# A change to a kernel

A Trainium2 kernel in raw Bass. Each change is traced through the code before it is run; then its result is given, and at the end why.

## The inputs

From the reference program:

~~~python
kernel_name = 'mk_adaln_ffn_d1_seqx_r4_737d5c'
~~~

The reference program's inputs, by name, type and shape:

~~~text
x: float32 [8, 256, 512]
cond_2048: float32 [8, 512]
L0_cond_W_emb: float32 [512, 1024]
L0_cond_b_emb: float32 [1024]
L0_cond_g_norm: float32 [512]
L0_cond_W_qkv: float32 [512, 1536]
L0_cond_g_q: float32 [32]
L0_cond_g_k: float32 [32]
L0_cond_W_out: float32 [512, 512]
L0_ffn_down_w: float32 [512, 256]
L0_ffn_down_b: float32 [256]
L0_ffn_up_w: float32 [256, 512]
L0_ffn_up_b: float32 [512]
L0_ffn_router_w: float32 [512, 8]
L0_ffn_router_b: float32 [8]
L0_ffn_shared_w1: float32 [256, 256]
L0_ffn_shared_b1: float32 [256]
L0_ffn_shared_w2: float32 [256, 256]
L0_ffn_shared_b2: float32 [256]
L0_ffn_core_w: float32 [512, 512]
L0_ffn_core_b: float32 [512]
L0_ffn_e0_w1: float32 [256, 256]
L0_ffn_e0_b1: float32 [256]
L0_ffn_e0_w2: float32 [256, 256]
L0_ffn_e0_b2: float32 [256]
L0_ffn_e1_w1: float32 [256, 512]
L0_ffn_e1_b1: float32 [512]
L0_ffn_e1_w2: float32 [512, 256]
L0_ffn_e1_b2: float32 [256]
L0_ffn_e2_w1: float32 [256, 768]
L0_ffn_e2_b1: float32 [768]
L0_ffn_e2_w2: float32 [768, 256]
L0_ffn_e2_b2: float32 [256]
L0_ffn_e3_w1: float32 [256, 1024]
L0_ffn_e3_b1: float32 [1024]
L0_ffn_e3_w2: float32 [1024, 256]
L0_ffn_e3_b2: float32 [256]
L0_ffn_e4_w1: float32 [256, 256]
L0_ffn_e4_b1: float32 [256]
L0_ffn_e4_w2: float32 [256, 256]
L0_ffn_e4_b2: float32 [256]
L0_ffn_e5_w1: float32 [256, 512]
L0_ffn_e5_b1: float32 [512]
L0_ffn_e5_w2: float32 [512, 256]
L0_ffn_e5_b2: float32 [256]
L0_ffn_e6_w1: float32 [256, 768]
L0_ffn_e6_b1: float32 [768]
L0_ffn_e6_w2: float32 [768, 256]
L0_ffn_e6_b2: float32 [256]
L0_ffn_e7_w1: float32 [256, 1024]
L0_ffn_e7_b1: float32 [1024]
L0_ffn_e7_w2: float32 [1024, 256]
L0_ffn_e7_b2: float32 [256]
~~~

## The kernel

This version passes the check below. Parts that the changes do not touch are left out, as marked.

~~~python
from contextlib import ExitStack
import concourse.bass as bass
from concourse import mybir
ALU = mybir.AluOpType
ACT = mybir.ActivationFunctionType
AX = mybir.AxisListType
F32 = mybir.dt.float32
F32R = mybir.dt.float32r
BF16 = mybir.dt.bfloat16
I32 = mybir.dt.int32
U32 = mybir.dt.uint32
P = 128
HID = [256, 512, 768, 1024, 256, 512, 768, 1024]
HEADS = 16
EPS = 1e-6
COST_LAMBDA = 1e-7
SHARED_SCALE = 0.1
class Sem:
    def __init__(self, sem):
        self.sem, self.count = sem, 0
    def inc(self, ins, by=1):
        ins.then_inc(self.sem, by)
        self.count += by
        return self.count
def adaln_moe_program(nc, a, out):
    x, cond = a["x"], a["cond"]
    NB, SEQ, D = x.shape
    L = a["up_w"].shape[0]
    E = len(HID)
    NT = NB * SEQ // P
    TB = SEQ // P
    KC = D // P
    LC = L // P
    DH = D // HEADS
    HG = 4
    LAG = 6
    NG = HEADS // HG
    BLK = 256
    HB = BLK // P
    NBK = [h // BLK for h in HID]
    B0 = [sum(NBK[:e]) for e in range(E + 1)]
    NEB = B0[E]
    MAXB = max(NBK)
    ST = 2 * P
    REGION = NB * SEQ + ST + 1
    FRONT = NB // 2
    MAXT = 2 * NB * SEQ // ST + E
    RING = 12
    UNIT = 512
    VW = DH + 1
    PVW = 96
    QW = 3 * DH
# ... lines 53 to 55 left out
    slots_dram = nc.dram_tensor("slots_scratch", [E * REGION, L], F32).ap()
    y_dram = nc.dram_tensor("y_scratch", [(MAXT + 1) * ST, L], F32).ap()
    ght_dram = nc.dram_tensor("ght_scratch", [P, NB, 2, LC * SEQ], F32).ap()
    NHALF = 2 * (NEB + 2)
    split_dram = nc.dram_tensor("split_scratch", [P, NHALF, 2, UNIT], F32).ap()
    with ExitStack() as top:
        def sbt(name, shape, dt=F32, ctx=top):
            return ctx.enter_context(nc.sbuf_tensor(name, shape, dt))
        def sem(name):
            return top.enter_context(nc.semaphore(name))
        bank = {n: top.enter_context(nc.psum_tensor("ps_" + n, [P, 512], F32))
# ... lines 67 to 79 left out
        KX = 2 * E + 1
        b1_col = sbt("b1_col", [P, NEB * HB])
        sb1_col = sbt("sb1_col", [P, HB])
        before = sbt("before", [P, P], BF16)
# ... lines 84 to 88 left out
        EARLY = 6
        SHARED_SLOT = EARLY - 1
        early = sbt("early", [P, EARLY * 4 * LC * BLK], F32R)
        ring_early = early[:].rearrange("p (r w s n) -> p r w s n", r=EARLY, w=2, s=2)
        d_misc, d_ws, d_early, d_we = sem("d_misc"), sem("d_ws"), sem("d_early"), [sem(f"d_we{e}") for e in range(E)]
        MISC = 2
        QB = 2
        xt_or_ght = sbt("xt_or_ght", [P, 2 * KC * SEQ], F32R)
        d_gh = [sem("d_gh0"), sem("d_gh1")]
        def load_gh(eng, buf, q):
            for s in range(2):
                eng.dma_start(buf[:, s, :].rearrange("p (b n) -> p b n", b=QB).bitcast(F32),
                              ght_dram[:, q * QB:(q + 1) * QB, s, :]).then_inc(d_gh[q % 2], 16)
        ght_early = xt_or_ght[:].rearrange("p (s n) -> p s n", s=2)
        def load_slot(eng, ring_slot, k, done):
            eng.dma_start(ring_slot.rearrange("p w s n -> p (w s n)").bitcast(F32),
                          split_dram[:, 2 * k + 2:2 * k + 4, :, :].rearrange("p w s n -> p (w s n)")).then_inc(done, 16)
        def expert_of(k):
            return next(e for e in range(E) if B0[e] <= k < B0[e + 1])
        v_step = Sem(sem("v_step"))
        v_chosen, e_rank, v_slot, d_slots = sem("v_chosen"), sem("e_rank"), sem("v_slot"), sem("d_slots")
        def ranks(pe, b, to):
            pe.wait_ge(v_chosen, b + 1)
            for t in range(TB):
                o = to[:, t * E:(t + 1) * E]
                pe.matmul(o, before[:], chosen[:, t, :], start=True, stop=False)
                mm = pe.matmul(o, ones[:], chosen_sum[:, t, :], start=False, stop=True)
            mm.then_inc(e_rank, 1)
        def place(dve, b, ranks_at):
            def step(ins):
                dve.wait_ge(v_step.sem, v_step.inc(ins))
# ... lines 120 to 128 left out
        def scatter(pool, b):
            pool.wait_ge(v_slot, b + 1)
            for t in range(TB):
                for k in range(2):
                    i = b * TB + t
                    pool.indirect_dma_start(
                        out=slots_dram, out_offset=bass.IndirectOffsetOnAxis(ap=slot_idx[:, k, i:i + 1], axis=0),
                        in_=gh_tok[:, t, :], in_offset=None, bounds_check=E * REGION - 1,
                        oob_is_err=True).then_inc(d_slots, 16)
        with ExitStack() as ph:
            def sb(name, shape, dt=F32):
                return sbt(name, shape, dt, ph)
            def pair(name, shape):
                return sb(name + "_hi", shape, F32R), sb(name + "_lo", shape, F32R)
            w_qkv = [early[:, i * KC * 3 * D:(i + 1) * KC * 3 * D].rearrange("p (c n) -> p c n", c=KC) for i in range(2)]
            assert 2 * KC * 3 * D == EARLY * 4 * LC * BLK
            w_out = pair("w_out", [P, KC, D])
            w_core = pair("w_core", [P, KC, D])
            LE = L + E
# ... lines 148 to 195 left out
            def stack_free(eng, b, h):
                eng.wait_ge(v_Tlo, NG * b + h // HG + 1)
                if h >= 8:
                    eng.wait_ge(e_ST, HEADS * b + h - 8 + 1)
                elif b >= 1:
                    eng.wait_ge(e_ST, HEADS * b)
                    if h >= HG:
                        eng.wait_ge(e_down, TB * b)
            def by_feature(g, part):
                pieces = group_T[:, g % 2, :].rearrange("p (i n) -> p i n", i=4)
                return pieces[:, 0:4:3, :] if part else pieces[:, 1:3, :]
            def stack_of(h):
                return stacks[0:QW, h % 8, :]
# ... lines 209 to 239 left out
            HALF_STEPS = [(10, 13)] + [(1, 3, 5, 8, 10, 13, 15)] * (NB - 2) + [()]
            ZERO_STEPS = (0, 3, 6, 9, 12)
            ZEROS = len(ZERO_STEPS) + 1
# ... lines 243 to 247 left out
            def x_split(b):
                return 2 * (KC + b)
            def half_buf(u):
                return passage[:, 2 * (u % 2):2 * (u % 2) + 2, :]
            def wait_halves(eng, b):
                n = sum(len(steps) for steps in HALF_STEPS[:b + 1])
                if HALF_STEPS[b]:
                    eng.wait_ge(d_split[0], 16 * ((n + 1) // 2))
                    eng.wait_ge(d_split[1], 16 * (n // 2))
# ... lines 257 to 264 left out
            NPART = len(parts)
            T_STEPS = tuple(HG * (g - 1) for g in range(2, NG))
            down_bank = b_a[0], b_pv
            def chunk_bank(b, n):
                return (b_mm, b_pv, b_t[0], b_a[0], b_s[0], b_s[1])[n] if b == 0 else b_mm
            def stage_of(n):
                return stage[n]
            W_QKV_PARTS, W_OUT_PARTS, W_CORE_PARTS, W_DOWN_PARTS = KC, KC + 1, KC + 2, KC + 3
            block = ph.enter_context(nc.Block())
            SMALL = 2
            ROWS = 4
            P_IDENT, P_ZEROS, P_CONSTS, P_VONES, P_EYE = 2, 3, 7, 9, 9 + KC
            E_CONDT, E_ADA, E_ADAT = 1, 1 + KC, 2 + KC
            V_CONDT, V_AFFINE, V_GAINS = 1, 2, 3
            @block.sync
            def _(sp):
                def load_emb(c):
                    sp.dma_start(emb_stage[c], a["w_emb"].rearrange("(c p) n -> p c n", p=P)[:, c, :]).then_inc(d_wemb[c], 16)
                def load_small():
                    sp.dma_start(bemb_col[:], a["b_emb"]).then_inc(d_small, 16)
                    sp.dma_start(gnorm_col[:], a["g_norm"]).then_inc(d_small, 16)
                def load_rows():
                    sp.dma_start(gqk[:], a["g_q"].partition_broadcast(P)).then_inc(d_rows, 16)
                    sp.dma_start(gk_b[:], a["g_k"].partition_broadcast(P)).then_inc(d_rows, 16)
                    sp.dma_start(down_bias[:], a["down_b"].partition_broadcast(P)).then_inc(d_rows, 16)
                    sp.dma_start(router_bias[:], a["router_b"].partition_broadcast(P)).then_inc(d_rows, 16)
                def load_part(n):
                    src, _, size = parts[n]
                    if n >= KC:
                        sp.wait_ge(v_wsplit.sem, (1, 3, 4)[n - KC])
                    dst = stage_of(n)[:, 0:size]
                    if len(src.shape) == 3:
                        dst = dst.rearrange("p (c n) -> p c n", c=KC)
                    sp.dma_start(dst, src).then_inc(d_w[n % KC], 16)
                def load_x(b):
                    sp.dma_start(resid[:, b * TB:(b + 1) * TB, :], xt_dram[:, b * TB:(b + 1) * TB, :]).then_inc(d_x[b % 4], 16)
# ... lines 301 to 316 left out
                def load_half(u):
                    if u >= 2:
                        sp.wait_ge(p_half, u - 1)
                    sp.dma_start(half_src[:, u % 2, :], halves[u]).then_inc(d_half[u % 2], 16)
                def store_half(u):
                    sp.wait_ge(p_half, u + 1)
                    sp.dma_start(split_dram[:, u, :, :], half_buf(u).bitcast(F32)).then_inc(d_split[u % 2], 16)
                def build_stack(b, h):
                    stack_free(sp, b, h)
                    g, j = h // HG, h % HG
                    pieces = group_T[j * DH:(j + 1) * DH, g % 2, :].rearrange("p (i n) -> p i n", i=4).bitcast(F32)
                    for r in range(2):
                        sp.dma_start(stacks[r * DH:(r + 1) * DH, h % 8, :].rearrange("p (a n) -> p a n", a=2).bitcast(F32),
                                     pieces[:, r:r + 3:2, :]).then_inc(d_stack[h % 8], 16)
                def store_ght(b):
                    sp.wait_ge(v_ghT, b + 1)
                    sp.dma_start(ght_dram[:, b, :, :], half_split[:].bitcast(F32)).then_inc(d_ght, 16)
# ... lines 334 to 340 left out
                def fill_zeros(i):
                    n = (MAXT + 1) * ST // P // len(ZERO_STEPS)
                    assert n * P * len(ZERO_STEPS) == (MAXT + 1) * ST
                    sp.dma_start(y_dram.rearrange("(n p) d -> p n d", p=P)[:, i * n:(i + 1) * n, :],
                                 gh_tok[:, 0, :].unsqueeze(1).to_broadcast([P, n, L])).then_inc(d_yzero, 16)
                def fill_zero_rows():
                    sp.dma_start(slots_dram.rearrange("(e r) d -> e r d", r=REGION)[:, 0, :], gh_tok[0:E, 0, :]).then_inc(d_yzero, 16)
                for h in range(2 * HG):
                    build_stack(0, h)
                for b in range(NB):
                    for s in range(HEADS + LAG):
# ... lines 352 to 367 left out
                        if b == NB - 1 and s == HEADS - 2:
# ... lines 369 to 372 left out
                            load_slot(sp, ring_early[:, SHARED_SLOT], -1, d_ws)
                            for k in range(EARLY - 1):
                                load_slot(sp, ring_early[:, k], k, d_early)
                    if b + 1 < NB:
# ... lines 377 to 399 left out
                def bias(i):
                    pool.tensor_tensor(resid[:, i, :], resid[:, i, :], bias_out[:, 0, :], ALU.add).then_inc(p_bias, 1)
                def between(b, n):
                    if n == 0 and b == 0:
                        pool.wait_ge(d_bias, 32)
                        pool.tensor_tensor(bias_out[:, 0, :], bias_out[:, 0, :], bias_out[:, 1, :], ALU.add).then_inc(p_bias, 1)
                        pool.wait_ge(p_bias, 1)
                    if n < TB:
                        pool.wait_ge(v_xs, TB * (b + 1))
                        pool.wait_ge(a_ssx, TB * (b + 1))
                        bias(b * TB + n)
# ... lines 411 to 427 left out
                def half_lo(u):
                    pool.wait_ge(a_half, u + 1)
                    pool.tensor_tensor(half_buf(u)[:, 1, :], half_src[:, u % 2, :], half_buf(u)[:, 0, :].bitcast(F32),
                                       ALU.subtract).then_inc(p_half, 1)
# ... lines 432 to 445 left out
                def row_squares(b):
                    act.wait_ge(d_x[b % 4], 16 * (b // 4 + 1))
                    for t in range(TB):
                        i = b * TB + t
                        if i >= 2:
                            act.wait_ge(a_ssx, i - 1)
                        act.activation(junk[:, i % 2, :], resid[:, i, :], ACT.Square,
                                       accum_out=ssx[:, i:i + 1]).then_inc(a_ssx, 1)
                def split_hi(n):
                    act.wait_ge(d_w[n % KC], 16 * (n // KC + 1))
                    if n == W_QKV_PARTS:
                        act.wait_ge(p_const, P_EYE)
                    _, (hi, _), size = parts[n]
                    a_wsplit.inc(act.activation(hi, stage_of(n)[:, 0:size], ACT.Copy))
                def x_affine(b):
                    for c in range(KC):
                        src = (b_t[1], b_a[1])[c // 2][:, (c % 2) * SEQ:(c % 2 + 1) * SEQ]
                        if c % 2 == 0:
                            act.wait_ge(e_xT, 2 * b + c // 2 + 1)
                        if c == 0:
                            act.wait_ge(e_xT, 2 * b + 2)
                        act.activation(xs[:, c * SEQ:(c + 1) * SEQ], src, ACT.Identity,
                                       bias=aff_shift[:, c, b:b + 1], scale=aff_scale[:, c, b:b + 1]).then_inc(a_xaff, 1)
                def select_heads(b):
                    if b >= 1:
                        act.wait_ge(e_core, TB * b)
                    r0 = 1 if b >= 1 else 0
                    act.activation(stacks[QW:QW + HG, r0 * HG:2 * HG, SEQ:2 * SEQ].rearrange("p (r j) n -> p r j n", j=HG),
                                   ident[QW:QW + HG, QW:QW + HG].unsqueeze(1).unsqueeze(3).to_broadcast([HG, 2 - r0, HG, SEQ]),
                                   ACT.Copy).then_inc(a_sel, 1)
                def copy_chunk(b, n):
                    act.wait_ge(e_qkv, 6 * b + n + 1)
                    src = chunk_bank(b, n)
                    if n < 4:
                        act.activation(qkraw[:, b % 2, n, :], src[:], ACT.Copy).then_inc(a_mm, 1)
                    else:
                        act.activation(v_tok[:, n - 4, :, 0:DH], src[:].rearrange("p (h d) -> p h d", d=DH),
                                       ACT.Copy).then_inc(a_mm, 1)
                def squares(n):
                    if n >= 2:
                        act.wait_ge(v_ss, n - 1)
                    act.wait_ge(e_qkv, n + 1)
                    act.activation(sq[:, n % 2, :], chunk_bank(0, n)[:], ACT.Square).then_inc(a_sq, 1)
                def T_hi(b, g):
                    act.wait_ge(e_T, NG * b + g + 1)
                    if b >= 1 or g >= 2:
                        act.wait_ge(e_S, HEADS * b + HG * (g - 1))
                    act.activation(by_feature(g, 0), b_t[0][:].rearrange("p (a n) -> p a n", a=2), ACT.Copy).then_inc(a_Thi, 1)
                def build_high(b, h):
                    stack_free(act, b, h)
                    j = h % HG
                    act.dma_start(stacks[2 * DH:QW, h % 8, :].bitcast(F32),
                                  group_T[j * DH:(j + 1) * DH, h // HG % 2, SEQ:3 * SEQ].bitcast(F32)).then_inc(d_stack[h % 8], 16)
                def load_table(func):
                    if a_table.count:
                        act.wait_ge(a_table.sem, a_table.count)
                    a_table.inc(act.activation(table_in[:], ident[0:1, 0:1], func))
                def exp(b, h):
                    act.wait_ge(e_ST, HEADS * b + h + 1)
                    act.activation(att[:, h % 4, :], b_a[h % 2][:], ACT.Exp).then_inc(a_exp, 1)
                def half_hi(u):
                    act.wait_ge(d_half[u % 2], 16 * (u // 2 + 1))
                    if u >= 2:
                        act.wait_ge(d_split[u % 2], 16 * (u // 2))
                    act.activation(half_buf(u)[:, 0, :], half_src[:, u % 2, :], ACT.Copy).then_inc(a_half, 1)
# ... lines 511 to 603 left out
            def _(dve):
                def step(ins):
                    dve.wait_ge(v_step.sem, v_step.inc(ins))
                def rsqrt(dst, tmp, src, mean_over):
                    step(dve.tensor_scalar(src, src, 1.0 / mean_over, EPS, ALU.mult, ALU.add))
                    step(dve.tensor_single_scalar(tmp.bitcast(I32), src.bitcast(I32), 1, ALU.logical_shift_right))
                    step(dve.tensor_scalar(dst.bitcast(I32), tmp.bitcast(I32), -1, 0x5F3759DF, ALU.mult, ALU.add))
                    for _ in range(3):
                        newton(dst, tmp, src)
                def newton(dst, tmp, src):
                    step(dve.tensor_tensor(tmp, dst, dst, ALU.mult))
                    step(dve.scalar_tensor_tensor(out=tmp, in0=tmp, scalar=-0.5, in1=src, op0=ALU.mult, op1=ALU.mult))
                    step(dve.scalar_tensor_tensor(out=dst, in0=tmp, scalar=1.5, in1=dst, op0=ALU.add, op1=ALU.mult))
                def rsqrt_part(part, dst, tmp, src, mean_over):
                    if part > 0:
                        newton(dst, tmp, src)
                    else:
                        step(dve.tensor_scalar(src, src, 1.0 / mean_over, EPS, ALU.mult, ALU.add))
                        step(dve.tensor_single_scalar(tmp.bitcast(I32), src.bitcast(I32), 1, ALU.logical_shift_right))
                        step(dve.tensor_scalar(dst.bitcast(I32), tmp.bitcast(I32), -1, 0x5F3759DF, ALU.mult, ALU.add))
                def split_lo(n):
                    dve.wait_ge(a_wsplit.sem, n + 1)
                    _, (hi, lo), size = parts[n]
                    v_wsplit.inc(dve.tensor_tensor(lo, stage_of(n)[:, 0:size], hi.bitcast(F32), ALU.subtract))
                def split_lo_piece(n, i, pieces):
                    dve.wait_ge(a_wsplit.sem, n + 1)
                    _, (hi, lo), size = parts[n]
                    at = slice(i * size // pieces, (i + 1) * size // pieces)
                    ins = dve.tensor_tensor(lo[:, at], stage_of(n)[:, at], hi[:, at].bitcast(F32), ALU.subtract)
                    if i == pieces - 1:
                        v_wsplit.inc(ins)
                def scale_x(b):
                    for t in range(TB):
                        i = b * TB + t
                        dve.tensor_scalar(xs[:, t * D:(t + 1) * D], resid[:, i, :], rx[:, i:i + 1], None,
                                          ALU.mult).then_inc(v_xs, 1)
                def split_x_chunk(c):
                    dve.wait_ge(a_xaff, c + 1)
                    hi, lo = (w[:, c, :] for w in xt)
                    dve.tensor_copy(hi, xs[:, c * SEQ:(c + 1) * SEQ]).then_inc(v_xT, 1)
                    dve.wait_ge(v_xT, 2 * c + 1)
                    dve.tensor_tensor(lo, xs[:, c * SEQ:(c + 1) * SEQ], hi.bitcast(F32), ALU.subtract).then_inc(v_xT, 1)
                def split_x(b):
                    dve.wait_ge(a_xaff, KC * (b + 1))
                    hi, lo = (w.rearrange("p c s -> p (c s)") for w in xt)
                    dve.tensor_copy(hi, xs[:]).then_inc(v_xT, 1)
                    dve.wait_ge(v_xT, x_split(b) - 1)
                    dve.tensor_tensor(lo, xs[:], hi.bitcast(F32), ALU.subtract).then_inc(v_xT, 1)
                def sum_squares(b, n):
                    if b == 0:
                        dve.wait_ge(a_sq, n + 1)
                    else:
                        dve.wait_ge(p_sq, 4 * (b - 1) + n + 1)
                    dve.tensor_reduce(ss[:, n, :], sq[:, n % 2, :].rearrange("p (h d) -> p h d", d=DH),
                                      AX.X, ALU.add).then_inc(v_ss, 1)
                def head_norms(b):
                    dve.wait_ge(v_ss, 4 * (b + 1))
                    if b == 0:
                        dve.wait_ge(a_mm, 4)
                    flat = lambda t: t[:].rearrange("p n h -> p (n h)")
                    rsqrt(flat(rs), rs_b[:], flat(ss), DH)
                    dve.wait_ge(p_gq, 2 * (b + 1))
                def normalise(b, ns, heads=slice(0, HEADS)):
                    for n in ns:
                        q = qkraw[:, b % 2, n, :].rearrange("p (h d) -> p h d", d=DH)[:, heads, :]
                        dve.tensor_tensor(q, q, rs[:, n, heads].unsqueeze(2).to_broadcast([P, heads.stop - heads.start, DH]),
                                          ALU.mult).then_inc(v_qn, 1)
                def T_lo(b, g):
                    dve.wait_ge(a_Thi, NG * b + g + 1)
                    dve.tensor_tensor(by_feature(g, 1), b_t[0][:].rearrange("p (a n) -> p a n", a=2),
                                      by_feature(g, 0).bitcast(F32), ALU.subtract).then_inc(v_Tlo, 1)
                def choose(b):
                    tiles = slice(b * TB, (b + 1) * TB)
                    dve.wait_ge(v_logits, TB * (b + 1))
                    for t in range(TB):
                        ins = dve.max(top8[:, t, :], logits[:, b * TB + t, :])
                        v_step.inc(ins)
                    dve.wait_ge(v_step.sem, v_step.count)
# ... lines 682 to 697 left out
                def norm(b, g):
                    dve.wait_ge(e_PV, NG * b + g + 1)
                    pv = b_pv[:].rearrange("p (t n) -> p t n", t=TB)[:, :, 0:HG * VW].rearrange("p t (j w) -> p t j w", w=VW)
                    dve.reciprocal(rden[:], pv[:, :, :, DH]).then_inc(v_rden, 1)
                    dve.wait_ge(v_rden, NG * b + g + 1)
                    for t in range(TB):
                        o = o_tok[:, t, g * HG * DH:(g + 1) * HG * DH].rearrange("p (j d) -> p j d", d=DH)
                        dve.tensor_tensor(o, pv[:, t, :, 0:DH], rden[:, t, :].unsqueeze(2).to_broadcast([P, HG, DH]),
                                          ALU.mult).then_inc(v_norm, 1)
                def row_max(b, h):
                    dve.wait_ge(e_S, HEADS * b + h + 1)
                    dve.tensor_reduce(rowmax[:, (h // HG) % 2, :, h % HG], b_s[h % 2][:].rearrange("p (t k) -> p t k", t=TB),
                                      AX.X, ALU.max).then_inc(v_max, 1)
                dve.wait_ge(e_ada, E_CONDT)
                dve.tensor_copy(condT[:], b_s[0][:, 0:KC * NB].rearrange("p (c b) -> p c b", b=NB)).then_inc(v_ada, 1)
# ... lines 713 to 827 left out
            def _(pe):
                def three(out_ap, lhs, rhs, first, last):
                    pe.matmul(out_ap, lhs[0], rhs[0], start=first, stop=False)
                    pe.matmul(out_ap, lhs[0], rhs[1], start=False, stop=False)
                    return pe.matmul(out_ap, lhs[1], rhs[0], start=False, stop=last)
# ... lines 833 to 844 left out
                CHUNKS = [(0, 0), (0, 1), (1, 0), (1, 1), (0, 2), (1, 2)]
# ... lines 846 to 886 left out
                def max_T(b, g):
                    pe.wait_ge(v_max, HEADS * b + HG * (g + 1))
                    if g == 0:
                        pe.wait_ge(a_xaff, KC * min(b + 2, NB))
                    else:
                        pe.wait_ge(v_mrow, 2 * (NG * b + g))
                    for t in range(TB):
                        mm = pe.transpose(b_t[1][0:HG, t * P:(t + 1) * P], rowmax[:, g % 2, t, :], ident[:])
                    mm.then_inc(e_mT, 1)
                def scores_T(b, h):
# ... lines 897 to 903 left out
                    else:
                        if b >= 1:
                            pe.wait_ge(v_ghT, b)
                        pe.wait_ge(a_xaff, KC * min(b + 2, NB))
                    st = stacks[0:QW + HG, h % 8, :]
                    for k in range(TB):
# ... lines 910 to 942 left out
                def feat(w, c):
                    return w[:, c // 2, (c % 2) * SEQ:(c % 2 + 1) * SEQ]
                def y_T(b):
                    pe.wait_ge(v_oT, 2 * (b + 1))
                    if b == 0:
                        pe.wait_ge(v_wsplit.sem, W_OUT_PARTS)
                    for f in range(KC):
                        for c in range(KC):
                            mm = three(b_s[f // 2][:, (f % 2) * SEQ:(f % 2 + 1) * SEQ],
                                       [w[:, c, f * P:(f + 1) * P] for w in w_out], [feat(w, c) for w in oT],
                                       c == 0, c == KC - 1)
                        if f % 2 == 1:
                            mm.then_inc(e_yT, 1)
# ... lines 956 to 968 left out
                def core(b, t):
                    if t == 0:
                        pe.wait_ge(a_gyhi, 2 * (b + 1))
                        pe.wait_ge(v_gylo, 2 * (b + 1))
                    for c in range(KC):
                        mm = three(b_s[t][:], [feat(w, c)[:, t * P:(t + 1) * P] for w in gyT],
                                   [w[:, c, :] for w in w_core], c == 0, c == KC - 1)
                    mm.then_inc(e_core, 1)
                def gh_T(b):
                    pe.wait_ge(a_gh, TB * (b + 1))
                    pe.wait_ge(v_logits, TB * (b + 1))
                    for c in range(LC):
                        for t in range(TB):
                            mm = pe.transpose(b_a[0][:, c * SEQ + t * P:c * SEQ + (t + 1) * P], gh_tok[:, t, c * P:(c + 1) * P], ident[:])
                    mm.then_inc(e_ghT, 1)
# ... lines 984 to 998 left out
                pe.wait_ge(v_adarow, 1)
                for f in range(2 * KC):
                    mm = pe.transpose(b_s[1][:, f * NB:(f + 1) * NB], ada_row[:, f * P:(f + 1) * P], ident[0:NB, 0:NB])
                mm.then_inc(e_ada, 1)
                for c in range(KC):
                    for n in range(4):
                        qkv(0, n, c)
                x_T(1)
                for n in range(4, 6):
                    for c in range(KC):
                        qkv(0, n, c)
                qk_T(0, 0)
                for b in range(NB):
                    for s in range(HEADS + LAG + 1):
                        if s < HEADS and b + 1 < NB:
                            qkv(b + 1, s // HG, s % HG)
                        if b == 0 and s == 0:
                            qk_T(0, 1)
                        if s in T_STEPS:
                            qk_T(b, s // HG + 1)
                        if s == HEADS + 1:
                            max_T(b, NG - 1)
                        if LAG <= s < HEADS + LAG:
                            scores_T(b, s - LAG)
                        if 1 <= s <= HEADS:
                            scores(b, s - 1)
                        if s > LAG:
                            values(b, s - LAG - 1)
                        if HG < s < HEADS and s % HG == 1:
                            max_T(b, s // HG - 1)
                    o_T(b)
                    if b >= 1:
                        ranks(pe, b - 1, b_pv)
                    if b + 1 < NB:
                        for c in range(1, KC):
                            qkv(b + 1, 4, c)
                    y_T(b)
                    if b + 1 < NB:
                        for c in range(KC):
                            qkv(b + 1, 5, c)
                        qk_T(b + 1, 0)
                    if b + 2 < NB:
                        x_T(b + 2)
                    down(b)
                    if b + 1 < NB:
                        qk_T(b + 1, 1)
                    core(b, 0)
                    gh_T(b)
                    core(b, 1)
        with ExitStack() as ph:
            def sb(name, shape, dt=F32):
                return sbt(name, shape, dt, ph)
            def pair(name, shape):
                return sb(name + "_hi", shape, F32R), sb(name + "_lo", shape, F32R)
            acc = sb("acc", [P, NT, L])
            ring_late = sb("ring_late", [P, RING - EARLY, 2, 2, LC * BLK], F32R)
            def ring_slot(r):
                return ring_early[:, r] if r < EARLY else ring_late[:, r - EARLY]
            ght_late = sb("ght_late", [P, 2, QB * LC * SEQ], F32R)
            ght_buf = ght_early, ght_late[:]
            hid_f = sb("hid_f", [P, 2, HB, ST])
            hid = pair("hid", [P, 2, HB, ST])
            x_slots = gh_tok
            assert ST == TB * P
            xT = pair("x_T", [P, LC * ST])
            y_slots = sb("y_slots", [P, 2, L])
            w_up_t = sb("w_up", [P, LC, 2, D], F32R)
            w_up = w_up_t[:, :, 0, :], w_up_t[:, :, 1, :]
            count_i = sb("count_i", [P, E], I32)
            tiles_f = sb("tiles_f", [P, E])
            first_f = sb("first_f", [P, E + 1])
            row_f = sb("row_f", [P, 3, E])
            route_i = sb("route_i", [P, 3, E + 1], I32)
            y_rows = sb("y_rows", [P, 2, NT])
            y_idx = sb("y_idx", [P, 2, NT], U32)
            picked = sb("picked2", [P, 2, NT, E])
            ex = sb("ex", [P, NT, E])
            gate = sb("gate", [P, 2, NT])
            gate_by_row = sb("gate_by_row", [P, 2, NT])
            is_lower = sb("is_lower", [P, 4, NT])
            zz = sb("zz", [P, 4, NT])
            gx = sb("gx", [P, NT, KX])
            corr_rhs = sb("corr_rhs", [KX, L])
            table_of, told = sb("table_of", [1, 1]), sb("told", [1, E])
            accT = pair("accT", [P, 2, LC * P])
            YR, YL = 8, 4
            LOWER_SLOT, UPPER_SLOT, SHARED_AGAIN = 8, 10, 11
            assert NEB + LOWER_SLOT >= 2 * RING + B0[E - 1] - NEB and B0[E - 1] % RING < LOWER_SLOT and NEB % RING <= LOWER_SLOT
            y_lower = ring_late[:, LOWER_SLOT - EARLY:LOWER_SLOT - EARLY + 2].bitcast(F32).rearrange("p r w s (i l) -> p (r w s i) l", l=L)
            y_upper = ring_late[:, UPPER_SLOT - EARLY].bitcast(F32).rearrange("p w s (i l) -> p (w s i) l", l=L)
            gxT = sb("gxT", [KX, NT * P])
            assert LC * BLK == D == UNIT
            d_out = sem("d_out")
            d_pad, d_xs, d_y, d_m = sem("d_pad"), sem("d_xs"), sem("d_y"), sem("d_m")
            d_lower, d_ws_again, s_lower, s_stored = [sem(f"d_lower{g}") for g in range(NT // YL)], sem("d_ws_again"), sem("s_lower"), sem("s_stored")
            d_gh_again, p_by_row = sem("d_gh_again"), Sem(sem("p_by_row"))
            d_got = [sem(f"d_got{r}") for r in range(YR)]
            pk, vk = Sem(sem("pk")), Sem(sem("vk"))
            v_tiles, v_rows, v_idx = sem("v_tiles"), sem("v_rows"), sem("v_idx")
            v_gate, a_gate, v_gates = sem("v_gate"), sem("a_gate"), sem("v_gates")
            e_h, a_gelu, v_hhi, v_hlo = sem("e_h"), sem("a_gelu"), sem("v_hhi"), sem("v_hlo")
            e_y, a_y, a_table = sem("e_y"), sem("a_y"), sem("a_table2")
            e_x, a_xhi, v_xlo = sem("e_x"), sem("a_xhi"), sem("v_xlo")
            d_up, d_corr, a_expert = sem("d_up"), sem("d_corr"), sem("a_expert")
            e_count, v_count = sem("e_count"), sem("v_count")
            e_gxT, v_gxT, e_corr, v_sum = sem("e_gxT"), sem("v_gxT"), sem("e_corr"), sem("v_sum")
            e_aT, a_ahi, v_alo, e_up, v_up = sem("e_aT"), sem("a_ahi"), sem("v_alo"), sem("e_up"), sem("v_up")
            h_bank = ((bank["mm"], bank["pv"]), (bank["t0"], bank["t1"]))
            y_bank = ((bank["s0"], bank["s1"]), (bank["a0"], bank["a1"]))
            x_bank = bank["a1"]
            rank_bank, count_bank = y_bank[1]
            H0, Y0, PER_TILE = FRONT * HB, FRONT * 2, MAXB * HB
            def event(T, k, hb):
                return T * PER_TILE + (H0 + k * HB + hb + 1)
            def step_of(nb, k, hb):
                return 1 + (MAXB - nb) * HB if (k, hb) == (nb - 1, HB - 1) else 1
            def first_tiles(eng, first, upto):
                if not first:
                    eng.wait_ge(v_tiles, 1)
                    first.append(0)
                while len(first) <= upto:
                    e = len(first)
                    first.append(eng.value_load(route_i[0:1, 0, e:e + 1], min_val=e, max_val=MAXT - E + e))
            def rows(dram, first):
                return dram[bass.ds(first, ST), :].rearrange("(t p) d -> p t d", p=P)
            P_ZERO, P_CONST, P_BY_ROW = 1, 3, 6
            def load_blocks(eng, k0, k1):
                for k in range(k0, k1):
                    load_slot(eng, ring_slot(k % RING), k, d_we[expert_of(k)])
            def gather(pool, to, k, i, done):
                pool.indirect_dma_start(
                    out=to, out_offset=None, in_=y_dram,
                    in_offset=bass.IndirectOffsetOnAxis(ap=y_idx[:, k, i:i + 1], axis=0),
                    bounds_check=(MAXT + 1) * ST - 1, oob_is_err=True).then_inc(done, 16)
            block = ph.enter_context(nc.Block())
            @block.sync
            def _(sp):
                load_gh(sp, ght_buf[1], 1)
                sp.wait_ge(v_rows, 1)
                sp.wait_ge(pk.sem, P_ZERO)
                for e in range(E):
                    r = sp.value_load(route_i[0:1, 1, e:e + 1], min_val=e * REGION + 1, max_val=(e + 1) * REGION - ST)
                    sp.dma_start(rows(slots_dram, r), y_slots[:]).then_inc(d_pad, 16)
                first = []
                first_tiles(sp, first, 1)
                sp.wait_ge(d_slots, 16 * 2 * NT)
                sp.wait_ge(d_pad, 16 * E)
                for e in range(E):
                    first_tiles(sp, first, e + 1)
                    if e == E - 3:
                        sp.dma_start(corr_rhs[E:2 * E, :], a["e_b2"]).then_inc(d_corr, 16)
                        sp.dma_start(corr_rhs[2 * E:KX, :], a["s_b2"].unsqueeze(0)).then_inc(d_corr, 16)
                    with sp.Fori(first[e], first[e + 1]) as T:
                        sp.wait_ge(e_x, T + 1)
                        sp.dma_start(x_slots[:], rows(slots_dram, nc.s_assert_within(
                            (T - first[e]) * ST + e * REGION, e * REGION, (e + 1) * REGION - ST,
                            skip_runtime_bounds_check_because="T is a tile of expert e, which has at most REGION // ST"))).then_inc(d_xs, 16)
                sp.wait_ge(e_x, first[E] + 1)
                sp.dma_start(x_slots[:], rows(slots_dram, 0)).then_inc(d_xs, 16)
                sp.wait_ge(d_y, first[E - 1] * 16 + 32)
                for e in range(E):
                    sp.dma_start(corr_rhs[e:e + 1, :], y_dram[bass.ds(first[e] * ST + ST, 1), :]).then_inc(d_m, 16)
                sp.wait_ge(d_y, first[E] * 16 + 16)
                sp.sem_inc(s_stored, 1)
                for i in range(NT):
                    sp.wait_ge(v_up, i + 1)
                    sp.dma_start(out_dram[:, i, :], resid[:, i, :]).then_inc(d_out, 16)
                sp.wait_ge(d_out, 16 * NT)
            @block.gpsimd
            def _(pool):
                pk.inc(pool.memset(y_slots[:], 0.0))
                pk.inc(pool.memset(gx[:, :, E:2 * E], 1.0))
                pk.inc(pool.memset(gx[:, :, 2 * E:KX], SHARED_SCALE))
                scatter(pool, NB - 1)
                def gates_by_row():
                    def step(ins):
                        pool.wait_ge(p_by_row.sem, p_by_row.inc(ins))
                    pool.wait_ge(v_gates, 1)
                    pool.wait_ge(v_idx, 1)
                    for k in range(2):
                        step(pool.tensor_tensor(is_lower[:, 2, :], gate[:, 0, :], is_lower[:, k, :], ALU.mult))
                        step(pool.tensor_tensor(is_lower[:, 3, :], gate[:, 1, :], is_lower[:, 1 - k, :], ALU.mult))
                        step(pool.tensor_tensor(gate_by_row[:, k, :], is_lower[:, 2, :], is_lower[:, 3, :], ALU.add))
                    assert p_by_row.count == P_BY_ROW
                def load_in_turn(k0, k1):
                    for k in range(k0, k1):
                        load_blocks(pool, k, k + 1)
                        n = k + 1 - max(B0[expert_of(k)], EARLY - 1)
                        pool.wait_ge(d_we[expert_of(k)], 16 * n)
                pool.wait_ge(e_y, Y0)
                gates_by_row()
                pool.wait_ge(a_expert, 1)
                load_in_turn(EARLY - 1, RING)
                for e in range(1, E):
                    k0, k1 = RING + B0[e - 1], min(RING + B0[e], NEB)
                    if k0 < k1:
                        pool.wait_ge(a_expert, e)
                        load_in_turn(k0, k1)
                pool.dma_start(w_up_t[:].bitcast(F32), split_dram[:, NHALF - LC:NHALF, :, :]).then_inc(d_up, 16)
                for q in range(2, NB // QB):
                    for s in range(2):
                        pool.dma_start(ght_buf[q % 2][:, s, :].rearrange("p (b n) -> p b n", b=QB).bitcast(F32),
                                       ght_dram[:, q * QB:(q + 1) * QB, s, :]).then_inc(d_gh_again, 16)
                    pool.wait_ge(d_gh_again, 32 * (q - 1))
                pool.wait_ge(a_expert, expert_of(SHARED_AGAIN) + 1)
                load_slot(pool, ring_slot(SHARED_AGAIN), -1, d_ws_again)
                pool.wait_ge(v_idx, 1)
                pool.wait_ge(s_lower, 1)
                for i in range(NT):
                    gather(pool, y_lower[:, i, :], 0, i, d_lower[i // YL])
                pool.wait_ge(s_stored, 1)
                for i in range(NT):
                    if i >= YR:
                        pool.wait_ge(v_sum, i - YR + 1)
                    gather(pool, y_upper[:, i % YR, :], 1, i, d_got[i % YR])
            @block.scalar
            def _(act):
                def gelu(bank_, k, hb, bias):
                    return act.activation(hid_f[:, k % 2, hb, :], bank_[:, 0:ST], ACT.Gelu, bias=bias)
                act.wait_ge(v_gate, 1)
                act.activation(ex[:], ex[:], ACT.Exp).then_inc(a_gate, 1)
                act.wait_ge(v_gate, 2)
                act.activation(zz[:, 2, :], zz[:, 2, :], ACT.Exp).then_inc(a_gate, 1)
                act.activation(table_of[:], ident[0:1, 0:1], ACT.Gelu).then_inc(a_table, 1)
                act.wait_ge(d_misc, 16 * MISC)
                first = []
                for u in range(FRONT + 1):
                    if u < FRONT:
                        for hb in range(HB):
                            act.wait_ge(e_h, u * HB + hb + 1)
                            gelu(h_bank[u % 2][hb], u, hb, sb1_col[:, hb:hb + 1]).then_inc(a_gelu, 1)
                    if u >= 1:
                        for tt in range(2):
                            act.wait_ge(e_y, (u - 1) * 2 + tt + 1)
                            act.activation(acc[:, (u - 1) * 2 + tt, :], y_bank[(u - 1) % 2][tt][:, 0:L], ACT.Copy,
                                           scale=SHARED_SCALE).then_inc(a_y, 1)
                act.wait_ge(pk.sem, P_ZERO)
                act.dma_start(rows(y_dram, 0), y_slots[:]).then_inc(d_y, 16)
                first_tiles(act, first, 1)
                act.wait_ge(e_x, 2)
                act.activation(xT[0][:], x_bank[:], ACT.Copy).then_inc(a_xhi, 1)
                for e in range(E):
                    nb = NBK[e]
                    first_tiles(act, first, e + 1)
                    with act.Fori(first[e], first[e + 1]) as T:
                        for k in range(nb):
                            for hb in range(HB):
                                act.wait_ge(e_h, event(T, k, hb))
                                g = (B0[e] + k) * HB + hb
                                gelu(h_bank[k % 2][hb], k, hb, b1_col[:, g:g + 1]).then_inc(a_gelu, step_of(nb, k, hb))
                        act.wait_ge(e_x, T + 3)
                        act.activation(xT[0][:], x_bank[:], ACT.Copy).then_inc(a_xhi, 1)
                        act.wait_ge(d_y, T * 16 + 16)
                        if e == E - 1:
                            act.sem_inc(s_lower, 1)
                        for tt in range(2):
                            act.wait_ge(e_y, T * 2 + (Y0 + tt + 1))
                            act.activation(y_slots[:, tt, :], y_bank[0][tt][:, 0:L], ACT.Copy).then_inc(a_y, 1)
                        act.wait_ge(a_y, T * 2 + (Y0 + 2))
                        act.dma_start(rows(y_dram, T * ST + ST), y_slots[:]).then_inc(d_y, 16)
                    act.activation(told[:, e:e + 1], ident[0:1, 0:1], ACT.Copy).then_inc(a_expert, 1)
                for j in range(NB - FRONT + 1):
                    if j < NB - FRONT:
                        for hb in range(HB):
                            act.wait_ge(e_h, event(first[E], j, hb))
                            gelu(h_bank[j % 2][hb], j, hb, sb1_col[:, hb:hb + 1]).then_inc(a_gelu, 1)
                    if j >= 1:
                        for tt in range(2):
                            act.wait_ge(e_y, first[E] * 2 + (Y0 + (j - 1) * 2 + tt + 1))
                            act.activation(acc[:, (FRONT + j - 1) * 2 + tt, :], y_bank[j % 2][tt][:, 0:L], ACT.Copy,
                                           scale=SHARED_SCALE).then_inc(a_y, 1)
                for i in range(NT):
                    act.wait_ge(e_aT, i + 1)
                    if i >= 2:
                        act.wait_ge(e_up, i - 1)
                    act.activation(accT[0][:, i % 2, :], bank[("t0", "t1")[i % 2]][:, 0:LC * P], ACT.Copy).then_inc(a_ahi, 1)
            @block.vector
            def _(dve):
                def step(ins):
                    dve.wait_ge(vk.sem, vk.inc(ins))
                def split_hid(k, hb, done, by):
                    dve.wait_ge(a_gelu, done)
                    dve.tensor_copy(hid[0][:, k % 2, hb, :], hid_f[:, k % 2, hb, :]).then_inc(v_hhi, by)
                    dve.wait_ge(v_hhi, done)
                    dve.tensor_tensor(hid[1][:, k % 2, hb, :], hid_f[:, k % 2, hb, :], hid[0][:, k % 2, hb, :].bitcast(F32),
                                      ALU.subtract).then_inc(v_hlo, by)
                def logits_down():
                    step(dve.tensor_reduce(zz[:, 0, :], logits[:], AX.X, ALU.max))
                    dve.tensor_tensor(ex[:], logits[:], zz[:, 0, :].unsqueeze(2).to_broadcast([P, NT, E]),
                                      ALU.subtract).then_inc(v_gate, 1)
                def probabilities():
                    dve.wait_ge(a_gate, 1)
                    step(dve.tensor_reduce(zz[:, 0, :], ex[:], AX.X, ALU.add))
                    step(dve.reciprocal(zz[:, 1, :], zz[:, 0, :]))
                    step(dve.tensor_tensor(picked[:, 1], onehot[:, 1], ex[:], ALU.mult))
                    step(dve.tensor_reduce(zz[:, 2, :], picked[:, 1], AX.X, ALU.add))
                    step(dve.tensor_tensor(zz[:, 2, :], zz[:, 2, :], zz[:, 1, :], ALU.mult))
                    dve.tensor_tensor(zz[:, 2, :], zz[:, 2, :], zz[:, 1, :], ALU.subtract).then_inc(v_gate, 1)
                def gates():
                    dve.wait_ge(a_gate, 2)
                    step(dve.tensor_scalar(zz[:, 3, :], zz[:, 2, :], 1.0, None, ALU.add))
                    step(dve.reciprocal(gate[:, 0, :], zz[:, 3, :]))
                    step(dve.tensor_tensor(gate[:, 1, :], gate[:, 0, :], zz[:, 2, :], ALU.mult))
                    for k in range(2):
                        step(dve.tensor_tensor(picked[:, k], onehot[:, k], gate[:, k, :].unsqueeze(2).to_broadcast([P, NT, E]), ALU.mult))
                    step(dve.tensor_tensor(picked[:, 0], picked[:, 0], picked[:, 1], ALU.add))
                    dve.wait_ge(pk.sem, P_CONST)
                    dve.tensor_scalar(gx[:, :, 0:E], picked[:, 0], -1.0, 1.0, ALU.mult, ALU.add).then_inc(v_gates, 1)
                logits_down()
                place(dve, NB - 1, rank_bank)
                dve.wait_ge(e_count, 1)
                dve.tensor_copy(counts[:], count_bank[:, 0:E]).then_inc(v_count, 1)
                dve.wait_ge(v_count, 1)
                step(dve.tensor_tensor(row_f[:, 0, :], region0[:], counts[:], ALU.add))
                dve.tensor_copy(route_i[:, 1, 0:E], row_f[:, 0, :]).then_inc(v_rows, 1)
                probabilities()
                def tiles():
                    step(dve.tensor_copy(count_i[:], counts[:]))
                    step(dve.tensor_single_scalar(count_i[:], count_i[:], ST.bit_length() - 1, ALU.logical_shift_right))
                    step(dve.tensor_copy(tiles_f[:], count_i[:]))
                    step(dve.tensor_scalar(first_f[:, 0:1], counts[:, 0:1], 0.0, None, ALU.mult))
                    for e in range(E):
                        step(dve.scalar_tensor_tensor(out=first_f[:, e + 1:e + 2], in0=tiles_f[:, e:e + 1], scalar=1.0,
                                                      in1=first_f[:, e:e + 1], op0=ALU.add, op1=ALU.add))
                    dve.tensor_copy(route_i[:, 0, :], first_f[:]).then_inc(v_tiles, 1)
                def route():
                    step(dve.tensor_scalar(row_f[:, 2, :], first_f[:, 0:E], 1.0 + 1.0 / ST, float(ST), ALU.add, ALU.mult))
                    step(dve.tensor_tensor(row_f[:, 2, :], row_f[:, 2, :], region0[:], ALU.subtract))
                    for k in range(2):
                        step(dve.tensor_tensor(picked[:, k], onehot[:, k], row_f[:, 2, :].unsqueeze(1).to_broadcast([P, NT, E]), ALU.mult))
                    step(dve.tensor_reduce(y_rows[:], picked[:], AX.X, ALU.add))
                    step(dve.tensor_tensor(y_rows[:], y_rows[:], slotf[:], ALU.add))
                    by_row = picked[:, 0, 0:2 * NT // E, :].rearrange("p a e -> p (a e)").rearrange("p (k i) -> p k i", k=2)
                    v0, v1 = y_rows[:, 0, :], y_rows[:, 1, :]
                    vk.inc(dve.tensor_tensor(is_lower[:, 0, :], v0, v1, ALU.is_lt))
                    vk.inc(dve.tensor_tensor(is_lower[:, 1, :], v1, v0, ALU.is_lt))
                    vk.inc(dve.tensor_tensor(by_row[:, 0, :], v0, v1, ALU.min))
                    step(dve.tensor_tensor(by_row[:, 1, :], v0, v1, ALU.max))
                    dve.tensor_copy(y_idx[:], by_row).then_inc(v_idx, 1)
                def add_lower(i):
                    dve.wait_ge(d_lower[i // YL], 16 * YL)
                    step(dve.scalar_tensor_tensor(out=acc[:, i, :], in0=y_lower[:, i, :], scalar=gate_by_row[:, 0, i:i + 1],
                                                  in1=acc[:, i, :], op0=ALU.mult, op1=ALU.add))
                tiles()
                first = []
                for u in range(FRONT):
                    for hb in range(HB):
                        split_hid(u, hb, u * HB + hb + 1, 1)
                    if u == 0:
                        gates()
                    if u == 1:
                        route()
                first_tiles(dve, first, 1)
                for q in range(NT // 4):
                    dve.wait_ge(e_gxT, q + 1)
                    dve.tensor_copy(gxT[:, q * 4 * P:(q + 1) * 4 * P], h_bank[q // 2][q % 2][0:KX, :]).then_inc(v_gxT, 1)
                dve.wait_ge(a_xhi, 1)
                dve.tensor_tensor(xT[1][:], x_bank[:], xT[0][:].bitcast(F32), ALU.subtract).then_inc(v_xlo, 1)
                for e in range(E):
                    nb = NBK[e]
                    first_tiles(dve, first, e + 1)
                    with dve.Fori(first[e], first[e + 1]) as T:
                        for k in range(nb):
                            for hb in range(HB):
                                split_hid(k, hb, event(T, k, hb), step_of(nb, k, hb))
                        dve.wait_ge(a_xhi, T + 2)
                        dve.tensor_tensor(xT[1][:], x_bank[:], xT[0][:].bitcast(F32), ALU.subtract).then_inc(v_xlo, 1)
                dve.wait_ge(p_by_row.sem, P_BY_ROW)
                for j in range(NB - FRONT):
                    for hb in range(HB):
                        split_hid(j, hb, event(first[E], j, hb), 1)
                    for i in range(j * 2, (j + 1) * 2):
                        add_lower(i)
                for i in range(NT + 2):
# ... lines 1373 to 1392 left out
            def _(pe):
                def terms(lhs, rhs):
                    return ((lhs[0], rhs[0]), (lhs[0], rhs[1]), (lhs[1], rhs[0]))
                def hidden(out_bank, slot, hb, x_by_feature):
                    k_terms = []
                    for c in range(LC):
                        o = c * BLK + hb * P
                        k_terms += terms([ring_slot(slot)[:, 0, i, o:o + P] for i in range(2)], x_by_feature(c))
                    for i, (l, r) in enumerate(k_terms):
                        mm = pe.matmul(out_bank[:, 0:ST], l, r, start=i == 0, stop=i == len(k_terms) - 1)
                    return mm
                def output(banks, slot, parity, hb, first_of_tile, last_of_tile):
                    for tt in range(2):
                        lhs = [w[:, parity, hb, tt * P:(tt + 1) * P] for w in hid]
                        for i, (l, r) in enumerate(terms(lhs, [ring_slot(slot)[:, 1, s, hb * L:(hb + 1) * L] for s in range(2)])):
                            mm = pe.matmul(banks[tt][:, 0:L], l, r, start=first_of_tile and i == 0, stop=last_of_tile and i == 2)
                        if last_of_tile:
                            mm.then_inc(e_y, 1)
                def shared_hidden(u, slot):
                    q = u // QB
                    if u % QB == 0:
                        if u < FRONT:
                            pe.wait_ge(d_gh[q % 2], 32)
                        else:
                            pe.wait_ge(d_gh_again, 32 * (q - 1))
                    for hb in range(HB):
                        hidden(h_bank[u % 2][hb], slot, hb,
                               lambda c: [ght_buf[q % 2][:, s, (u % QB) * LC * SEQ + c * SEQ:(u % QB) * LC * SEQ + (c + 1) * SEQ]
                                          for s in range(2)]).then_inc(e_h, 1)
                def x_T(ready):
                    pe.wait_ge(d_xs, ready)
                    for c in range(LC):
                        for t in range(2):
                            mm = pe.transpose(x_bank[:, c * ST + t * P:c * ST + (t + 1) * P], x_slots[:, t, c * P:(c + 1) * P], ident[:])
                    mm.then_inc(e_x, 1)
# ... lines 1428 to 1454 left out
                for e in range(E):
                    nb = NBK[e]
                    if e == 0:
                        pe.wait_ge(d_early, 16 * (EARLY - 1))
                    if B0[e + 1] >= EARLY:
                        pe.wait_ge(d_we[e], 16 * (B0[e + 1] - max(B0[e], EARLY - 1)))
                    slots = [(B0[e] + k) % RING for k in range(nb)]
                    def expert_hidden(T, k):
                        for hb in range(HB):
                            hidden(h_bank[k % 2][hb], slots[k], hb,
                                   lambda c: [w[:, c * ST:(c + 1) * ST] for w in xT]).then_inc(e_h, step_of(nb, k, hb))
# ... lines 1466 to 1490 left out
                def corr(i):
                    if i >= 2:
                        pe.wait_ge(v_sum, i - 1)
                    pe.matmul(h_bank[0][i % 2][:, 0:L], gxT[:, i * P:(i + 1) * P], corr_rhs[:], start=True, stop=True).then_inc(e_corr, 1)
# ... lines 1495 to 1522 left out
def kernel(**inputs):
# ... lines 1524 to 1527 left out
    E = len(HID)
# ... lines 1529 to 1545 left out
    aps = {n: nc.dram_tensor(f"in_{n}", v.shape, mybir.dt.from_np(v.dtype), kind="ExternalInput").ap()
           for n, v in arrays.items()}
    out = nc.dram_tensor("out_0", c["x"].shape, F32, kind="ExternalOutput").ap()
# ... lines 1549 to 1552 left out
~~~

## The check

Each version is built for the chip and then run in the instruction-level simulator with its race detector on. The run must end, and the outputs must be finite and agree with the reference within bounds. A version can fail by a data race, a semaphore race, a deadlock, NaN or inf, wrong values, a read of memory that it has not written, or a refusal by the build. The simulator fills memory that was never written with NaN and refuses most reads of bytes that still belong to an earlier tile.

## Change 1, to the kernel above

~~~diff
--- before.py
+++ after.py
@@ -1183,8 +1183,9 @@
                 def load_in_turn(k0, k1):
                     for k in range(k0, k1):
                         load_blocks(pool, k, k + 1)
-                        n = k + 1 - max(B0[expert_of(k)], EARLY - 1)
-                        pool.wait_ge(d_we[expert_of(k)], 16 * n)
+                        if k > k0:
+                            n = k - max(B0[expert_of(k - 1)], EARLY - 1)
+                            pool.wait_ge(d_we[expert_of(k - 1)], 16 * n)
                 pool.wait_ge(e_y, Y0)
                 gates_by_row()
                 pool.wait_ge(a_expert, 1)
~~~

### Trace

1. There is one hunk, in `load_in_turn` on the gpsimd queue. Before, trip `k` issued block `k` and waited `d_we[expert_of(k)]` for that block. After, trip `k` issues block `k` and, only if `k > k0`, waits for block `k - 1` on `d_we[expert_of(k - 1)]`. Touched: semaphores `d_we[e]` and ring slots `k % RING`. Shapes and tiles are unchanged.

2. Constants. `HID` and `BLK = 256` give `NBK = [1,2,3,4,1,2,3,4]`, so `B0 = [0,1,3,6,10,11,13,16,20]` and `NEB = 20`. `EARLY - 1 = 5`, `RING = 12`. Blocks 0 to 4 arrive through `d_early`. Blocks 5 to 19 arrive here, each adding 16 to `d_we[expert_of(k)]`. Block 5 belongs to expert 2, 6 to 9 to expert 3, 10 to expert 4, 11 and 12 to expert 5, 13 to 15 to expert 6, 16 to 19 to expert 7.

3. Is the new count `n = k - max(B0[expert_of(k - 1)], EARLY - 1)` right? It equals the number of blocks of that expert among 5 to `k - 1`. For k = 6: 6 - max(3, 5) = 1, wait `d_we[2] >= 16`. For k = 11: expert 4, 11 - 10 = 1, wait 16. For k = 16: expert 6, 16 - 13 = 3, wait 48. No wait asks for more than has been issued, so none can hang.

4. Does dropping the wait after the last block of each call leave PE with unlanded weights? PE waits `d_we[e], 16 * (B0[e + 1] - max(B0[e], EARLY - 1))`: expert 2 waits 16, expert 3 waits 64, expert 5 waits 32, expert 7 waits 64. Each is the full total for that expert, so PE reads only after every one of its blocks has landed. That closes the read side.

5. Can two loads now overlap in one slot? Slots repeat at distance 12: 17 reuses slot 5, 18 reuses 6, 19 reuses 7. Call e = 3 issues 15 to 17 after `a_expert >= 3`, so expert 2 is finished, and PE had waited for block 5 before that. Call e = 4 waits `a_expert >= 4`, which puts expert 3 and blocks 6 and 7 behind it. Blocks in flight together use different slots. The later gathers into slots 8 and 9 wait `s_lower`, raised in expert 7's loop, after experts 3 to 6. The reload into slot 11 waits `a_expert >= 6`, past expert 5 and its block 11. No data overlap appears.

6. Is each pool wait met by one set of increments only? First trips: k = 5 issues on `d_we[2]`, no wait. k = 6 issues on `d_we[3]` and waits `d_we[2] >= 16`; only block 5 adds there, so that one is sound. k = 7 issues on `d_we[3]`, then waits `d_we[3] >= 16`. Blocks 6 and 7 are both outstanding on `d_we[3]`, together adding 32. No instruction between the two issues waits on `d_we[3]`.

7. Does the queue order close that? Both are SWDGE DMAs from one engine. The Trainium skill's DMA page says two DMAs through the same engine are not ordered, that each SDMA engine posts its own +1, and that with two DMAs in flight on one semaphore a wait for the earlier one can pass on early increments of the later. So 16 can be reached by parts of 6 and 7, or by 7 alone. Nothing in the printed lines excludes it.

8. Later trips repeat it. k = 8 waits `d_we[3] >= 32` with three issued; k = 9 waits 48 with four. k = 14 waits `d_we[6] >= 16` with 13 and 14 out. k = 17 waits `d_we[7] >= 16` with 16 and 17 out. k = 19 waits `d_we[7] >= 48` with four issued. The old text had exactly `n` loads issued at a wait for `16 * n`, so only a full landing could satisfy it.

9. Does a wrong early release damage data? The pool wait only paces the loads; consumers use the totals of step 4. Values would stay right, so the fault is in the semaphore discipline alone.

10. Forecast: counts, slots and PE totals hold, so no hang, data race or wrong value follows. The wait at k = 7 on `d_we[3] >= 16`, with blocks 6 and 7 both free to increment it, is ambiguous on every run, because pool issues both before waiting. The race detector should report a semaphore race there first.

Verdict before the run: it fails with a semaphore race (chance of passing: 8 in 100).

### Result

The version failed with a semaphore race.

~~~text
SemaphoreRace: Pool (I-8339) waits for semaphore $106 d_we3 >= 16, which can be met by Pool (I-8335) (incremented it to 16) and also by Pool (I-8337) (incremented it to 32): on hardware the wait may pass after either.
~~~

## Trying a fix

Steps 6 and 7 found it: d_we3 counts expert 3's blocks, so the wait for 16 meant for block 6 can also be met by block 7, the increment to 32. Adjacent blocks get separate semaphores, with each semaphore's previous load waited before reuse.

~~~diff
--- before.py
+++ after.py
@@ -1125,5 +1125,7 @@
             def load_blocks(eng, k0, k1):
                 for k in range(k0, k1):
-                    load_slot(eng, ring_slot(k % RING), k, d_we[expert_of(k)])
+                    load_slot(eng, ring_slot(k % RING), k, d_we[k % E])
+            def wait_block(eng, k):
+                eng.wait_ge(d_we[k % E], 16 * ((k - (EARLY - 1)) // E + 1))
             def gather(pool, to, k, i, done):
                 pool.indirect_dma_start(
@@ -1184,7 +1186,6 @@
                     for k in range(k0, k1):
                         load_blocks(pool, k, k + 1)
-                        if k > k0:
-                            n = k - max(B0[expert_of(k - 1)], EARLY - 1)
-                            pool.wait_ge(d_we[expert_of(k - 1)], 16 * n)
+                        if k > EARLY - 1:
+                            wait_block(pool, k - 1)
                 pool.wait_ge(e_y, Y0)
                 gates_by_row()
@@ -1458,6 +1459,6 @@
                     if e == 0:
                         pe.wait_ge(d_early, 16 * (EARLY - 1))
-                    if B0[e + 1] >= EARLY:
-                        pe.wait_ge(d_we[e], 16 * (B0[e + 1] - max(B0[e], EARLY - 1)))
+                    for k in range(max(B0[e], EARLY - 1), B0[e + 1]):
+                        wait_block(pe, k)
                     slots = [(B0[e] + k) % RING for k in range(nb)]
                     def expert_hidden(T, k):
~~~

Blocks 5 to 12 use eight distinct semaphores; 13 to 19 reuse those of 5 to 11. Pool still issues one block ahead, now across calls too, so each reuse follows a wait for the earlier load. PE's count of 16 is therefore safe from the later increment. No semaphore is added and no wait exceeds what is issued. The remaining risk is a use of d_we in a left-out line. Chance of passing: 88 in 100.

The patched version passed the check.

The run confirms that the race is gone and that the new counts end; the patched version was not run on a chip. The patch cures the fault: the one-block lead stays, and each semaphore is reused only after its earlier load was waited for. It gives up the change's skipped waits at the start of later calls; those for blocks 12, 14 and 17 serve pacing, not reuse. Whether a left-out line uses `d_we` cannot be seen here; the pass shows only that no such use failed the check.

## Why change 1 failed

The rule that decides the case: a wait for a count of DMA increments is sound only if every increment of that semaphore that it does not count is ordered after the wait or after the increments that it counts. By the Trainium skill's DMA page, two loads in flight on one semaphore are not so ordered, because early completions of the later one can fill the count. Before the change, each wait in `load_in_turn` asked for all that had been issued on its semaphore.

On a chip the early pass would only loosen pacing: PE waits for each expert's total, and `a_expert` guards slot reuse. By the code, likely no data harm; not run.

The trace in hindsight. Step 6 decided it, naming the exact wait and both loads. Step 7 has one false phrase: 16 can be reached "by 7 alone". SWDGE posts from all 16 engines, and the DMA page says each increment lands only after every earlier write of that engine, so block 7's +1 follows block 6's there. A mixture, two from some engines and none from others, is what can reach 16 early. The conclusion is unaffected. The counts in step 8 hold. The result settles the race; step 9's claim that values stay right rests on the PE totals and was not run.

To carry over. When a load loop is changed to issue the next DMA before waiting for the previous one, check at each wait whether the loads that may already be issued on that same semaphore add up to more than the value awaited. If they do, the increments that the wait does not count must be ordered after the wait or after those that it counts.
